# Second copy of the token-table entries and slots for the last four batches, with the scatter counts that go with it

A Trainium2 kernel in raw Bass, reviewed for correctness before it was run.

## The reference

~~~python
import numpy as np
import jax
import jax.numpy as jnp
def _softmax(x, axis=-1):
    return jax.nn.softmax(x, axis=axis)
def _gelu(x):
    return jax.nn.gelu(x, approximate=True)
def _silu(x):
    return jax.nn.silu(x)
def _sigmoid(x):
    return jax.nn.sigmoid(x)
def _layernorm(x, axis=-1, eps=1e-05):
    m = jnp.mean(x, axis=axis, keepdims=True)
    v = jnp.var(x, axis=axis, keepdims=True)
    return (x - m) / jnp.sqrt(v + eps)
def _scatter_add(tgt, idx, src, axis=0):
    return tgt.at[idx].add(src)
def _segment_sum(src, seg, n):
    return jax.ops.segment_sum(src, seg, n)
kernel_name = 'mk_xattn_ffn_d1_seqx_r4_78f309'
def setup_inputs(seed: int=0):
    np.random.seed(seed)
    _w = jnp.asarray
    def _rec_inputs():
        import jax
        import jax.numpy as jnp
        _rk = jax.random.key(seed)
        x = 7.22e-05 + 1 * jax.random.normal(jax.random.fold_in(_rk, 1), (8, 256, 256), jnp.float32)
        _lenS = 256 - jax.random.randint(jax.random.fold_in(_rk, 7), (8,), 0, max(1, 256 // 4) + 1, jnp.int32)
        _lenS2 = 256 - jax.random.randint(jax.random.fold_in(_rk, 8), (8,), 0, max(1, 256 // 4) + 1, jnp.int32)
        _ctx_1024P = jax.random.normal(jax.random.fold_in(_rk, 11), (8, 16, 256), jnp.float32)
        _ctx_1024c = jax.random.dirichlet(jax.random.fold_in(_rk, 511), 0.3 * jnp.ones((16,), jnp.float32), (8, 256))
        _ctx_1024t = jnp.einsum('bsk,bkd->bsd', _ctx_1024c, _ctx_1024P)
        _ctx_1024t = _ctx_1024t * jax.lax.rsqrt(jnp.mean(jnp.square(_ctx_1024t)) + 1e-12) * 0.953939
        ctx_1024 = 4.13588e-05 + 0.999923 * (_ctx_1024t + 0.3 * jax.random.normal(jax.random.fold_in(_rk, 611), (8, 256, 256), jnp.float32))
        return (x, ctx_1024)
    x, ctx_1024 = _rec_inputs()
    def _L0_xattn_setup():
        import jax, jax.numpy as jnp
        import numpy as np
        D_MODEL = 256
        key = jax.random.key(seed)
        ks = jax.random.split(key, 11)
        B, S, D = (4, 512, D_MODEL)
        scale = 1.0 / np.sqrt(D)
        inp = {'query': jax.random.normal(ks[0], (B, S, D), dtype=jnp.float32), 'key': jax.random.normal(ks[1], (B, S, D), dtype=jnp.float32), 'value': jax.random.normal(ks[2], (B, S, D), dtype=jnp.float32), 'Wq': jax.random.normal(ks[3], (D, D), dtype=jnp.float32) * scale, 'bq': jnp.zeros((D,), dtype=jnp.float32), 'Wk': jax.random.normal(ks[4], (D, D), dtype=jnp.float32) * scale, 'bk': jnp.zeros((D,), dtype=jnp.float32), 'Wv': jax.random.normal(ks[5], (D, D), dtype=jnp.float32) * scale, 'bv': jnp.zeros((D,), dtype=jnp.float32), 'Wo': jax.random.normal(ks[6], (D, D), dtype=jnp.float32) * scale, 'bo': jnp.zeros((D,), dtype=jnp.float32)}
        return inp
    _L0_xattn_all = _L0_xattn_setup()
    _L0_xattn_in = {k: v for k, v in _L0_xattn_all.items() if k in ('Wq', 'bq', 'Wk', 'bk', 'Wv', 'bv', 'Wo', 'bo')}
    del _L0_xattn_all
    def _L0_ffn_setup():
        import jax, jax.numpy as jnp
        import numpy as np
        NUM_EXPERTS = 8
        TOP_K = 2
        MOE_DIM = 512
        def _moe_forward(x, moe_router, moe_w13, moe_w2):
            b, s, d = x.shape
            x_flat = x.reshape(b * s, d)
            router_logits = jnp.einsum('td,de->te', x_flat, moe_router)
            topk_logits, topk_idx = jax.lax.top_k(router_logits, TOP_K)
            topk_weights = jax.nn.softmax(topk_logits, axis=-1).astype(x.dtype)
            tokens = x_flat.shape[0]
            expert_ids = topk_idx.reshape(tokens * TOP_K)
            dispatch_weights = topk_weights.reshape(tokens * TOP_K)
            sort_idx = jnp.argsort(expert_ids, axis=0)
            token_ids = jnp.arange(tokens * TOP_K, dtype=jnp.int32) // TOP_K
            token_ids_sort = token_ids[sort_idx]
            x_sort = x_flat[token_ids_sort]
            w_sort = dispatch_weights[sort_idx].astype(x_flat.dtype)
            group_sizes = jnp.bincount(expert_ids, length=NUM_EXPERTS).astype(jnp.int32)
            w13_out = jax.lax.ragged_dot(x_sort, moe_w13, group_sizes)
            gate, up = jnp.split(w13_out, [MOE_DIM], axis=-1)
            hidden = jax.nn.silu(gate) * up
            out_dispatch = jax.lax.ragged_dot(hidden, moe_w2, group_sizes)
            out_flat = jnp.zeros_like(x_flat).at[token_ids_sort].add(out_dispatch * w_sort[:, None], mode='drop')
            return out_flat.reshape(b, s, d)
        key = jax.random.key(seed)
        k1, k2, k3, k4 = jax.random.split(key, 4)
        B, S, D = (4, 512, 256)
        x = jax.random.normal(k1, (B, S, D), dtype=jnp.float32)
        moe_router = jax.random.normal(k2, (D, NUM_EXPERTS), dtype=jnp.float32) * 0.02
        moe_w13 = jax.random.normal(k3, (NUM_EXPERTS, D, 2 * MOE_DIM), dtype=jnp.float32) * 0.02
        moe_w2 = jax.random.normal(k4, (NUM_EXPERTS, MOE_DIM, D), dtype=jnp.float32) * 0.02
        return {'x': x, 'moe_router': moe_router, 'moe_w13': moe_w13, 'moe_w2': moe_w2}
    _L0_ffn_all = _L0_ffn_setup()
    _L0_ffn_in = {k: v for k, v in _L0_ffn_all.items() if k in ('moe_router', 'moe_w13', 'moe_w2')}
    del _L0_ffn_all
    return {'x': x, 'ctx_1024': ctx_1024, 'L0_xattn_Wq': _L0_xattn_in['Wq'], 'L0_xattn_bq': _L0_xattn_in['bq'], 'L0_xattn_Wk': _L0_xattn_in['Wk'], 'L0_xattn_bk': _L0_xattn_in['bk'], 'L0_xattn_Wv': _L0_xattn_in['Wv'], 'L0_xattn_bv': _L0_xattn_in['bv'], 'L0_xattn_Wo': _L0_xattn_in['Wo'], 'L0_xattn_bo': _L0_xattn_in['bo'], 'L0_ffn_moe_router': _L0_ffn_in['moe_router'], 'L0_ffn_moe_w13': _L0_ffn_in['moe_w13'], 'L0_ffn_moe_w2': _L0_ffn_in['moe_w2']}
def reference(x, ctx_1024, L0_xattn_Wq, L0_xattn_bq, L0_xattn_Wk, L0_xattn_bk, L0_xattn_Wv, L0_xattn_bv, L0_xattn_Wo, L0_xattn_bo, L0_ffn_moe_router, L0_ffn_moe_w13, L0_ffn_moe_w2):
    import jax
    import jax.numpy as jnp
    def _L0_xattn_ref(query, key, value, Wq, bq, Wk, bk, Wv, bv, Wo, bo):
        import jax, jax.numpy as jnp
        import numpy as np
        D_MODEL = 256
        d_model = query.shape[-1]
        q = jnp.einsum('bsd,ed->bse', query, Wq) + bq
        k = jnp.einsum('bsd,ed->bse', key, Wk) + bk
        v = jnp.einsum('bsd,ed->bse', value, Wv) + bv
        scores = jnp.einsum('bqe,bke->bqk', q, k) / jnp.sqrt(jnp.asarray(d_model, q.dtype))
        attn = jax.nn.softmax(scores, axis=-1)
        out = jnp.einsum('bqk,bke->bqe', attn, v)
        out = jnp.einsum('bqe,fe->bqf', out, Wo) + bo
        return out
    def _L0_ffn_ref(x, moe_router, moe_w13, moe_w2):
        import jax, jax.numpy as jnp
        import numpy as np
        NUM_EXPERTS = 8
        TOP_K = 2
        MOE_DIM = 512
        def _moe_forward(x, moe_router, moe_w13, moe_w2):
            b, s, d = x.shape
            x_flat = x.reshape(b * s, d)
            router_logits = jnp.einsum('td,de->te', x_flat, moe_router)
            topk_logits, topk_idx = jax.lax.top_k(router_logits, TOP_K)
            topk_weights = jax.nn.softmax(topk_logits, axis=-1).astype(x.dtype)
            tokens = x_flat.shape[0]
            expert_ids = topk_idx.reshape(tokens * TOP_K)
            dispatch_weights = topk_weights.reshape(tokens * TOP_K)
            sort_idx = jnp.argsort(expert_ids, axis=0)
            token_ids = jnp.arange(tokens * TOP_K, dtype=jnp.int32) // TOP_K
            token_ids_sort = token_ids[sort_idx]
            x_sort = x_flat[token_ids_sort]
            w_sort = dispatch_weights[sort_idx].astype(x_flat.dtype)
            group_sizes = jnp.bincount(expert_ids, length=NUM_EXPERTS).astype(jnp.int32)
            w13_out = jax.lax.ragged_dot(x_sort, moe_w13, group_sizes)
            gate, up = jnp.split(w13_out, [MOE_DIM], axis=-1)
            hidden = jax.nn.silu(gate) * up
            out_dispatch = jax.lax.ragged_dot(hidden, moe_w2, group_sizes)
            out_flat = jnp.zeros_like(x_flat).at[token_ids_sort].add(out_dispatch * w_sort[:, None], mode='drop')
            return out_flat.reshape(b, s, d)
        return _moe_forward(x, moe_router, moe_w13, moe_w2)
    x = x + _L0_xattn_ref(_layernorm(x, axis=-1), ctx_1024, ctx_1024, L0_xattn_Wq, L0_xattn_bq, L0_xattn_Wk, L0_xattn_bk, L0_xattn_Wv, L0_xattn_bv, L0_xattn_Wo, L0_xattn_bo)
    x = x + _L0_ffn_ref(_layernorm(x, axis=-1), L0_ffn_moe_router, L0_ffn_moe_w13, L0_ffn_moe_w2)
    return x
_drawn_inputs = setup_inputs
def setup_inputs(seed=0):
    import zlib
    import numpy as np
    out = dict(_drawn_inputs(seed))
    spreads = {'L0_xattn_bq': (0.0, 0.451),
     'L0_xattn_bk': (0.0, 0.8),
     'L0_xattn_bv': (0.0, 0.1),
     'L0_xattn_bo': (0.0, 0.1)}
    factors = {'L0_ffn_moe_router': 4.456, 'L0_ffn_moe_w13': 3.799, 'L0_ffn_moe_w2': 3.81}
    for name, (base, spread) in spreads.items():
        noise = np.random.default_rng([zlib.crc32(name.encode()), seed]).standard_normal(out[name].shape)
        drawn = base * np.exp(spread * noise) if base else spread * noise
        out[name] = jnp.asarray(drawn.astype(out[name].dtype))
    for name, factor in factors.items():
        out[name] = (out[name] * factor).astype(out[name].dtype)
    return out
~~~

## The kernel before

This version passed the check below.

Parts that the change does not touch are left out, as marked.

~~~python
from contextlib import ExitStack
import concourse.bass as bass
from concourse import mybir
F32 = mybir.dt.float32
F32R = mybir.dt.float32r
BF16 = mybir.dt.bfloat16
I32 = mybir.dt.int32
U32 = mybir.dt.uint32
ALU = mybir.AluOpType
ACT = mybir.ActivationFunctionType
AX_X = mybir.AxisListType.X
P = 128
EPS = 1e-5
TOP = 2
def at_least(engine, semaphore, count):
    if not (isinstance(count, int) and count <= 0):
        engine.wait_ge(semaphore, count)
def own(engine, semaphore):
    engine.wait_ge(semaphore, 1)
def xattn_moe(nc, x, ctx_in, wq, bq, wk, bk, wv, bv, wo, bo, router, w13, w2, out):
    B, S, D = x.shape
    NE, _, F2 = w13.shape
    F = F2 // 2
    T = B * S
    KD = D // P
    KF = F // P
    NS = S // P
    NBLK = (TOP * T + NE * (P - 1)) // P
    NMETA = NBLK + 1
    ROWS = NE * T
    SCALE = float(D) ** -0.5
    assert KD == 2 and NS == 2 and S == 256 and F == 512 and out.shape[0] == T + P
    xn_dram = nc.dram_tensor("xn_dram", (T + P, D), F32).ap()
    table = nc.dram_tensor("token_table", (ROWS + P, 2), I32).ap()
    with ExitStack() as ctx:
        def sb(name, shape, dt=F32):
            return ctx.enter_context(nc.sbuf_tensor(name, shape, dt))
        def bank(name):
            return ctx.enter_context(nc.psum_tensor(name, [P, 512], F32))
        def sem(name):
            return ctx.enter_context(nc.semaphore(name))
# ... lines 42 to 48 left out
        ones_b = sb("ones_b", [P, P], BF16)
        expert_no = sb("expert_no", [P, NS, TOP, NE])
        expert_row = sb("expert_row", [P, NS, NE])
        block_edge = sb("block_edge", [P, NE, T // P])
# ... lines 53 to 59 left out
        small = sb("small", [P, 2 * KD + 1])
        bvo = sb("bvo", [P, D])
        x_ln = sb("x_ln", [P, NS, D])
        x_res = sb("x_res", [P, NS, D])
        c_turn = sb("c_turn", [P, NS, D])
        c_val = sb("c_val", [P, NS, D])
        xn = sb("xn", [P, NS, D])
        xnT = sb("xnT", [P, KD, S])
        cT = sb("cT", [P, KD, S])
        qT = sb("qT", [P, KD, S])
        probs = sb("probs", [P, NS, S])
        pT = sb("pT", [P, NS, S])
        zT = sb("zT", [P, KD, S])
        x1 = sb("x1", [P, NS, D])
        xn2 = sb("xn2", [P, NS, D])
        x2T = sb("x2T", [P, KD, S])
        zero_f = x_res[:, 0, :]
        spare = x_res[:, 1, :].bitcast(I32).rearrange("p (c w) -> p c w", w=2)
        wq_sb, wk_sb, wv_sb, wo_sb, woT = probs, pT, zT, x1, xn2
        bq_wide, bv_wide = (x2T[:, n, :].rearrange("p (k c) -> p k c", k=KD) for n in range(2))
        st = sb("st", [P, 2, NS, 6])
        mv = sb("mv", [P, 2, NS, 2])
        rstd = sb("rstd", [P, 2, NS])
        var_eps = sb("var_eps", [P, 2, NS])
        smax = sb("smax", [P, NS])
        full_max = sb("full_max", [P, NS])
        nbias = sb("nbias", [P, NS])
        rowsum = sb("rowsum", [P, NS])
        rinv = sb("rinv", [P, NS])
        qbk = sb("qbk", [P, NS])
        logits = sb("logits", [P, NS, NE])
        top_v = sb("top_v", [P, NS, 8])
        top_i = sb("top_i", [P, NS, 8], U32)
        top_f = sb("top_f", [P, NS, TOP])
        onehot = sb("onehot", [P, NS, TOP, NE])
        member = sb("member", [P, NS, NE], BF16)
        so_far = sb("so_far", [P, NE], BF16)
        pos = sb("pos", [P, NS, NE])
        picked = sb("picked", [P, NS, TOP, NE])
        slot_f = sb("slot_f", [P, NS, TOP])
        slot = sb("slot", [P, NS, TOP], I32)
        gap = sb("gap", [P, NS])
        egap = sb("egap", [P, NS])
        egap1 = sb("egap1", [P, NS])
        entry = sb("entry", [P, NS, TOP, 2], I32)
        entry_f = entry[:].bitcast(F32)
        cnt = sb("cnt", [P, NE])
        over = xn[:, 0, 0:NE * (T // P)].rearrange("p (e n) -> p e n", e=NE)
        nblk = sb("nblk", [P, NE])
        ends = sb("ends", [P, NE])
        done, done_n = (z[:].rearrange("p k d -> p (k d)")[:, 0:NMETA * NE].rearrange("p (b e) -> p b e", b=NMETA)
                        for z in (cT, qT))
        blk_e = sb("blk_e", [P, NMETA])
        blk_s = sb("blk_s", [P, NMETA])
        blk_j = sb("blk_j", [P, NMETA])
        blk_r = sb("blk_r", [P, NMETA])
        meta = sb("meta", [P, 2, NMETA], I32)
        tab_g = sb("tab_g", [P, 2, 2], I32)
        tab_s = sb("tab_s", [P, 2, 2], I32)
        xgT_hi = sb("xgT_hi", [P, KD, P], F32R)
        xgT_lo = sb("xgT_lo", [P, KD, P], F32R)
        xg, y = c_turn, x_ln
        sg, h = (z[:].rearrange("p k d -> p (k d)") for z in (xnT, probs))
        hT = zT[:].rearrange("p k (j c) -> p (k j) c", c=P)
        banks = [bank(f"bank{n}") for n in range(8)]
        X, C, Q, SC, PT, Z, O, M = banks
        G, U, XG, HT, Y = banks[:5]
        s_wq, s_wk, s_wv, s_wo, s_small = (sem(f"s_{n}") for n in ("wq", "wk", "wv", "wo", "small"))
        s_xl, s_xs, s_raw, s_hi, s_lo = (sem(f"s_{n}") for n in ("xl", "xs", "raw", "hi", "lo"))
        s_w2 = sem("s_w2")
        s_rooms = [sem("s_room_early"), sem("s_room_late")]
        s_zeroed, s_filled = sem("s_zeroed"), sem("s_filled")
        s_const, s_pre, s_wide, s_spare = (sem(f"s_{n}") for n in ("const", "pre", "wide", "spare"))
        s_fold, s_folded = sem("s_fold"), sem("s_folded")
        s_xn, s_xnT, s_XT, s_CT, s_cT, s_cturn, s_cval = (
            sem(f"s_{n}") for n in ("xn", "xnT", "XT", "CT", "cT", "cturn", "cval"))
        s_Q, s_qT, s_QB, s_qbk, s_S, s_max, s_nb, s_exp, s_rinv = (
            sem(f"s_{n}") for n in ("Q", "qT", "QB", "qbk", "S", "max", "nb", "exp", "rinv"))
        s_PT, s_pT, s_Z, s_zT, s_O, s_x1, s_xb = (
            sem(f"s_{n}") for n in ("PT", "pT", "Z", "zT", "O", "x1", "xb"))
        s_st1, s_ve1, s_rs1, s_st2, s_ve2, s_rs2, s_xn2, s_X2, s_x2T = (
            sem(f"s_{n}") for n in ("st1", "ve1", "rs1", "st2", "ve2", "rs2", "xn2", "X2", "x2T"))
        s_bn1, s_bn2 = sem("s_bn1"), sem("s_bn2")
        s_store_x1, s_store_xn = sem("s_store_x1"), sem("s_store_xn")
        s_L, s_log, s_topv, s_topi, s_topf, s_gap, s_egap, s_eg1, s_hot, s_mem, s_acc = (
            sem(f"s_{n}") for n in ("L", "log", "topv", "topi", "topf", "gap", "egap", "eg1", "hot", "mem", "acc"))
        s_POS, s_pos, s_pick, s_slotf, s_slot, s_w0, s_w1, s_tok, s_scat = (
            sem(f"s_{n}") for n in ("POS", "pos", "pick", "slotf", "slot", "w0", "w1", "tok", "scat"))
        s_CNT, s_m, s_meta = sem("s_CNT"), sem("s_m"), sem("s_meta")
        s_tabg = [sem(f"s_tabg{n}") for n in range(2)]
        s_tabs = [sem(f"s_tabs{n}") for n in range(2)]
        s_gath = [sem(f"s_gath{n}") for n in range(2)]
        s_XG, s_xgh, s_xgl, s_G, s_U, s_silu, s_h, s_HT, s_hT, s_Y, s_y, s_add = (
            sem(f"s_{n}") for n in ("XG", "xgh", "xgl", "G", "U", "silu", "h", "HT", "hT", "Y", "y", "add"))
        x_v = x.rearrange("b (s p) d -> b p s d", p=P)
        c_v = ctx_in.rearrange("b (s p) d -> b p s d", p=P)
        w13_v = w13.rearrange("e (k p) f -> (e k) p f", p=P)
        w2_v = w2.rearrange("e (k p) d -> e p k d", p=P)
        rows_v = out[0:T].rearrange("(b s p) d -> b p s d", p=P, s=NS)
        xn_v = xn_dram[0:T].rearrange("(b s p) d -> b p s d", p=P, s=NS)
        def part(i):
            if not isinstance(i, int):
                return True, True, True, True
            return -1 <= i < B - 1, 0 <= i < B, 1 <= i <= B, 2 <= i <= B + 1
        def batches(engine, step):
            for i in range(-1, 3):
                step(i)
            with engine.Fori(3, B - 2) as i:
                step(i)
            for i in range(B - 2, B + 2):
                step(i)
        EARLY, LATE = B + 4, B + 6
        rooms = {EARLY: (c_val, pT), LATE: (bT, xnT)}
        assert NE * KD == LATE + 2
        def at_end(i):
            return EARLY + 1 if isinstance(i, int) and i == B + 1 else i + 3
        def through_raw(n):
            return n - sum(n > m for m in rooms) if isinstance(n, int) else n
        def halves_of(n):
            if isinstance(n, int) and n in rooms:
                return [(room[:].rearrange("p a d -> p (a d)"), c * F, F) for c, room in enumerate(rooms[n])]
            return [(w13_raw[:], 0, F2)]
        def blocks(engine, step):
            for b in range(3):
                step(0, b)
            with engine.Fori(1, (NBLK - 3) // 2) as j:
                step(j, 1)
                step(j, 2)
            for b in range(NBLK - 2, NBLK + 1):
                step(0, b)
        assert NBLK % 2 == 1
        block = ctx.enter_context(nc.Block())
        @block.sync
        def _(sp):
            def kp(w):
                return w.rearrange("(k p) d -> p k d", p=P)
            def norm_operand(b):
                at_least(sp, s_xn, b)
                sp.dma_start(x_ln[:], x_v[b]).then_inc(s_xl, 16)
            def turn_operand(b):
                at_least(sp, s_CT, b)
                sp.dma_start(c_turn[:], c_v[b]).then_inc(s_cturn, 16)
            def raw(n):
                free = n - 1 if isinstance(n, int) and n - 1 in rooms else n
                at_least(sp, s_lo, free)
                sp.dma_start(w13_raw[:], w13_v[n]).then_inc(s_raw, 16)
            def raw_in_rooms(n, used, count):
                sp.wait_ge(used, count)
                for src, at, cols in halves_of(n):
                    sp.dma_start(src, w13_v[n][:, at:at + cols]).then_inc(s_rooms[n == LATE], 16)
            sp.dma_start(wq_sb[:], kp(wq)).then_inc(s_wq, 16)
            sp.dma_start(wk_sb[:], kp(wk)).then_inc(s_wk, 16)
# ... lines 212 to 225 left out
            sp.wait_ge(s_spare, 2)
            sp.dma_start(table[0:ROWS].rearrange("(p c) w -> p (c w)", p=P),
                         spare.rearrange("p c w -> p (c w)")).then_inc(s_filled, 16)
            sp.dma_start(table[ROWS:ROWS + P].rearrange("(a c) w -> a (c w)", a=1),
                         spare[0:1].rearrange("p c w -> p (c w)")).then_inc(s_filled, 16)
            turn_operand(1)
            raw(1)
            raw(2)
            def step(i):
                nxt, cur, prev, prev2 = part(i)
                p = i - 1
                more = not isinstance(i, int) or i < B - 2
                if more and cur:
                    norm_operand(i + 2)
# ... lines 240 to 242 left out
                if more and cur:
                    turn_operand(i + 2)
                if not isinstance(i, int) or i >= 0:
                    raw(at_end(i))
                if isinstance(i, int) and i == B:
                    raw_in_rooms(EARLY, s_Z, B)
                    raw_in_rooms(LATE, s_Q, B)
                if cur:
                    sp.dma_start(w2_sb[:, bass.ds(i * (KF * D), KF * D)].rearrange("p (k d) -> p k d", k=KF),
                                 w2_v[i]).then_inc(s_w2, 16)
                if prev:
# ... lines 254 to 266 left out
            def first_row(j, c):
                return sp.value_load(meta[0:1, 1, bass.ds(2 * j + c, 1)], min_val=0, max_val=ROWS)
            def rows_gather(j, c):
                r = first_row(j, c)
                sp.dma_start(tab_g[:, c % 2, :], table[bass.ds(r, P), :]).then_inc(s_tabg[c % 2], 16)
            def rows_scatter(j, c):
                r = first_row(j, c)
                sp.dma_start(tab_s[:, c % 2, :], table[bass.ds(r, P), :]).then_inc(s_tabs[c % 2], 16)
            sp.wait_ge(s_meta, 1)
            sp.wait_ge(s_scat, 16 * B * NS * TOP)
            rows_gather(0, 0)
            rows_gather(0, 1)
            def load_rows(j, c):
                b = 2 * j + c
                if not isinstance(b, int) or b + 2 < NBLK:
                    sp.wait_ge(s_gath[c % 2], 16 * (j + c // 2 + 1))
                    rows_gather(j, c + 2)
                if not isinstance(b, int) or b < NBLK:
                    at_least(sp, s_add, 16 * (b - 1))
                    rows_scatter(j, c)
# ... lines 287 to 291 left out
        def _(act):
# ... lines 293 to 295 left out
            def high(n):
                if isinstance(n, int) and n in rooms:
                    act.wait_ge(s_rooms[n == LATE], 32)
                else:
                    act.wait_ge(s_raw, 16 * (through_raw(n) + 1))
                for src, at, cols in halves_of(n):
                    w = nc.scalar.activation(w13_hi[:, bass.ds(n * F2 + at, cols)], src, ACT.Copy)
                w.then_inc(s_hi, 1)
            high(0)
            folded(1, bT[:].rearrange("p k d -> p (k d)"), Z[:])
            def step(i):
# ... lines 307 to 329 left out
                if prev2:
                    act.wait_ge(s_gap, pp + 1)
                    nc.scalar.activation(egap[:], gap[:], ACT.Exp).then_inc(s_egap, 1)
                if cur:
                    act.wait_ge(s_PT, i + 1)
# ... lines 335 to 343 left out
                if isinstance(i, int) and i == -1:
                    folded(4, mvo[:].rearrange("p k d -> p (k d)"), SC[:])
                if not isinstance(i, int) or i >= 0:
                    high(at_end(i))
                if cur:
# ... lines 349 to 354 left out
            high(LATE)
            high(LATE + 1)
            def expert(j, c):
                b = 2 * j + c
                cur = not isinstance(b, int) or b < NBLK
                nxt = not isinstance(b, int) or b + 1 < NBLK
                if cur:
                    act.wait_ge(s_G, b + 1)
                    at_least(act, s_h, b)
                    nc.scalar.activation(sg, G[:], ACT.Silu).then_inc(s_silu, 1)
                if nxt:
                    act.wait_ge(s_XG, b + 2)
                    nc.scalar.activation(xgT_hi[:].rearrange("p k d -> p (k d)"), XG[:, 0:D], ACT.Copy).then_inc(s_xgh, 1)
                if not isinstance(b, int) or b >= 1:
                    act.wait_ge(s_Y, b)
                    act.wait_ge(s_tabs[(c + 1) % 2], 16 * (j + (c - 1) // 2 + 1))
                    at_least(act, s_add, 16 * (b - 2))
                    q = (c + 1) % 2
                    nc.scalar.activation(y[:, q, :], Y[:, 0:D], ACT.Copy,
                                         scale=tab_s[:, q, 1:2].bitcast(F32)).then_inc(s_y, 1)
            act.wait_ge(s_XG, 1)
            nc.scalar.activation(xgT_hi[:].rearrange("p k d -> p (k d)"), XG[:, 0:D], ACT.Copy).then_inc(s_xgh, 1)
            blocks(act, expert)
        @block.gpsimd
        def _(pool):
            g = nc.gpsimd
            g.memset(ident[:], 0.0).then_inc(s_const, 1)
            g.memset(before[:], 1.0).then_inc(s_const, 1)
            pool.wait_ge(s_const, 2)
            g.affine_select(out=ident[:], in_=ident[:], compare_op=ALU.not_equal, fill=1.0, base=0,
                            pattern=[[-1, P]], channel_multiplier=1).then_inc(s_const, 1)
            g.affine_select(out=before[:], in_=before[:], compare_op=ALU.is_gt, fill=0.0, base=0,
                            pattern=[[1, P]], channel_multiplier=-1).then_inc(s_const, 1)
            g.iota(spare[:, :, 0], [[1, P]], base=T, channel_multiplier=0).then_inc(s_spare, 1)
            g.memset(spare[:, :, 1], 0).then_inc(s_spare, 1)
            kw = dict(channel_multiplier=0, allow_small_or_imprecise_dtypes=True)
            g.iota(expert_no[:], [[0, NS], [0, TOP], [1, NE]], base=0, **kw).then_inc(s_const, 1)
            g.iota(expert_row[:], [[0, NS], [T, NE]], base=0, **kw).then_inc(s_const, 1)
            g.iota(block_edge[:], [[0, NE], [P, T // P]], base=0, **kw).then_inc(s_const, 1)
            g.iota(block_no[:], [[1, NMETA], [0, NE]], base=0, **kw).then_inc(s_const, 1)
            g.iota(entry[:, :, :, 0], [[P, NS], [0, TOP]], base=-S, channel_multiplier=1).then_inc(s_tok, 1)
            def rstd_of(which, s_in, s_eps, s_out, count):
                pool.wait_ge(s_in, count)
                g.tensor_scalar(var_eps[:, which, :], mv[:, which, :, 1], EPS, None, ALU.add).then_inc(s_eps, 1)
                pool.wait_ge(s_eps, count)
                g.tensor_tensor(rstd[:, which, :], var_eps[:, which, :], minus_half[:], ALU.pow).then_inc(s_out, 1)
            pool.wait_ge(s_pre, 2)
            rstd_of(0, s_st1, s_ve1, s_rs1, 1)
            def step(i):
                nxt, cur, prev, prev2 = part(i)
                n, p, pp = i + 1, i - 1, i - 2
                more = not isinstance(i, int) or i < B - 2
                if more:
                    rstd_of(0, s_st1, s_ve1, s_rs1, i + 3)
                if prev:
                    rstd_of(1, s_st2, s_ve2, s_rs2, p + 1)
                if cur:
                    pool.wait_ge(s_xs, 16 * (i + 1))
                    if isinstance(i, int):
                        pool.wait_ge(s_folded, 5)
                    for s in range(NS):
                        g.tensor_tensor(x_res[:, s, :], x_res[:, s, :], bvo[:], ALU.add).then_inc(s_xb, 1)
                if isinstance(i, int) and i == 1:
                    pool.wait_ge(s_filled, 32)
                if prev2:
                    pool.wait_ge(s_tok, 2 * pp + 2)
                    pool.wait_ge(s_slot, pp + 1)
                    pool.wait_ge(s_w1, pp + 1)
                    own(pool, s_const)
                    for s in range(NS):
                        for k in range(TOP):
                            g.indirect_dma_start(
                                out=table[:, :], out_offset=bass.IndirectOffsetOnAxis(ap=slot[:, s, k:k + 1], axis=0),
                                in_=entry[:, s, k, :], in_offset=None).then_inc(s_scat, 16)
            batches(pool, step)
            def gather(j, c):
                q = c % 2
                pool.wait_ge(s_tabg[q], 16 * (j + c // 2 + 1))
                own(pool, s_const)
                g.indirect_dma_start(
                    out=xg[:, q, :], out_offset=None, in_=xn_dram[:, :],
                    in_offset=bass.IndirectOffsetOnAxis(ap=tab_g[:, q, 0:1], axis=0)).then_inc(s_gath[q], 16)
            pool.wait_ge(s_store_xn, 16 * B)
            pool.wait_ge(s_store_x1, 16 * B)
            pool.wait_ge(s_zeroed, 32)
            gather(0, 0)
            gather(0, 1)
            def expert(j, c):
                b = 2 * j + c
                if not isinstance(b, int) or b + 2 < NBLK:
                    pool.wait_ge(s_XG, b + 1)
                    gather(j, c + 2)
                if not isinstance(b, int) or b >= 1:
                    q = (c + 1) % 2
                    pool.wait_ge(s_y, b)
                    at_least(pool, s_add, 16 * (b - 1))
                    own(pool, s_const)
                    g.indirect_dma_start(
                        out=out[:, :], out_offset=bass.IndirectOffsetOnAxis(ap=tab_s[:, q, 0:1], axis=0),
                        in_=y[:, q, :], in_offset=None, compute_op=ALU.add).then_inc(s_add, 16)
            blocks(pool, expert)
        @block.vector
        def _(dve):
            v = nc.vector
            v.memset(zero_f, 0.0).then_inc(s_pre, 1)
            v.memset(ones_f[:], 1.0).then_inc(s_wide, 1)
            v.memset(ones_b[:], 1.0).then_inc(s_wide, 1)
            v.memset(so_far[:], 0.0).then_inc(s_acc, 1)
            v.memset(minus_half[:], -0.5).then_inc(s_pre, 1)
            def norm_stats(which, src, s_bn, s_out, count):
                for s in range(NS):
                    v.bn_stats(st[:, which, s, :], src(s)).then_inc(s_bn, 1)
                for s in range(NS):
                    dve.wait_ge(s_bn, NS * (count - 1) + s + 1)
# ... lines 469 to 471 left out
            def norm_in_stats(b):
                dve.wait_ge(s_xl, 16 * (b + 1))
                at_least(dve, s_xn, b)
                norm_stats(0, lambda s: x_ln[:, s, :], s_bn1, s_st1, b + 1)
            def norm_in(b):
                dve.wait_ge(s_rs1, b + 1)
                at_least(dve, s_XT, b)
                for s in range(NS):
                    w = v.tensor_scalar(xn[:, s, :], x_ln[:, s, :], mv[:, 0, s, 0:1], rstd[:, 0, s:s + 1],
                                        ALU.subtract, ALU.mult)
                w.then_inc(s_xn, 1)
            norm_in_stats(0)
            norm_in(0)
            dve.wait_ge(s_small, 80)
            dve.wait_ge(s_wide, 2)
            for k in range(KD):
                v.tensor_scalar(bq_wide[:, k, :], ones_f[:], bias_col[:, 0, k:k + 1], None, ALU.mult).then_inc(s_wide, 1)
                v.tensor_scalar(bv_wide[:, k, :], ones_f[:], bias_col[:, 2, k:k + 1], None, ALU.mult).then_inc(s_wide, 1)
            def low(n):
                dve.wait_ge(s_hi, n + 1)
                for src, first, cols in halves_of(n):
                    at = bass.ds(n * F2 + first, cols)
                    w = v.tensor_tensor(w13_lo[:, at], src, w13_hi[:, at].bitcast(F32), ALU.subtract)
                w.then_inc(s_lo, 1)
            def rows(pp):
                dve.wait_ge(s_POS, pp + 1)
                v.tensor_tensor(pos[:].rearrange("p s e -> p (s e)"), M[:, 64:64 + NS * NE],
                                expert_row[:].rearrange("p s e -> p (s e)"), ALU.add).then_inc(s_pos, 1)
                dve.wait_ge(s_acc, NS * pp + 1)
                for s in range(NS):
                    v.tensor_tensor(so_far[:], so_far[:], member[:, s, :], ALU.add).then_inc(s_acc, 1)
                    dve.wait_ge(s_acc, NS * pp + s + 2)
                dve.wait_ge(s_pos, pp + 1)
                for k in range(TOP):
                    w = v.tensor_tensor(picked[:, :, k, :], onehot[:, :, k, :], pos[:], ALU.mult)
                w.then_inc(s_pick, 1)
                dve.wait_ge(s_egap, pp + 1)
                v.tensor_scalar(egap1[:], egap[:], 1.0, None, ALU.add).then_inc(s_eg1, 1)
                dve.wait_ge(s_pick, pp + 1)
                v.tensor_reduce(slot_f[:], picked[:], AX_X, ALU.add).then_inc(s_slotf, 1)
                at_least(dve, s_scat, 16 * NS * TOP * pp)
                dve.wait_ge(s_tok, 2 * pp + 1)
                v.tensor_scalar(entry[:, :, :, 0], entry[:, :, :, 0], float(S), None, ALU.add).then_inc(s_tok, 2)
                dve.wait_ge(s_slotf, pp + 1)
                v.tensor_copy(slot[:], slot_f[:]).then_inc(s_slot, 1)
                dve.wait_ge(s_eg1, pp + 1)
                v.reciprocal(entry_f[:, :, 0, 1], egap1[:]).then_inc(s_w0, 1)
                dve.wait_ge(s_w0, pp + 1)
                v.tensor_tensor(entry_f[:, :, 1, 1], egap[:], entry_f[:, :, 0, 1], ALU.mult).then_inc(s_w1, 1)
            low(0)
            def step(i):
                nxt, cur, prev, prev2 = part(i)
                n, p, pp = i + 1, i - 1, i - 2
                more = not isinstance(i, int) or i < B - 2
                if isinstance(i, int) and i == B + 1:
                    low(EARLY)
                if cur:
                    dve.wait_ge(s_S, i + 1)
                    at_least(dve, s_nb, i)
                    v.tensor_reduce(smax[:], SC[:].rearrange("p (s k) -> p s k", s=NS), AX_X, ALU.max).then_inc(s_max, 1)
                    dve.wait_ge(s_max, 2 * i + 1)
                    dve.wait_ge(s_qbk, i + 1)
                    v.scalar_tensor_tensor(out=full_max[:], in0=smax[:], scalar=SCALE, in1=qbk[:],
                                           op0=ALU.mult, op1=ALU.add).then_inc(s_max, 1)
                    dve.wait_ge(s_max, 2 * i + 2)
                    at_least(dve, s_exp, NS * i)
                    v.tensor_tensor(nbias[:], qbk[:], full_max[:], ALU.subtract).then_inc(s_nb, 1)
                if more:
                    norm_in_stats(i + 2)
                if isinstance(i, int) and i == 0:
                    low(2)
                if prev2:
                    dve.wait_ge(s_L, pp + 1)
                    at_least(dve, s_topi, NS * pp)
                    v.tensor_copy(logits[:].rearrange("p s e -> p (s e)"), M[:, 0:NS * NE]).then_inc(s_log, 1)
                    dve.wait_ge(s_log, pp + 1)
                    own(dve, s_pre)
                    for s in range(NS):
                        v.max(top_v[:, s, :], logits[:, s, :]).then_inc(s_topv, 1)
                    for s in range(NS):
                        dve.wait_ge(s_topv, NS * pp + s + 1)
                        own(dve, s_pre)
                        v.max_index(top_i[:, s, :], top_v[:, s, :], logits[:, s, :]).then_inc(s_topi, 1)
                    v.tensor_tensor(gap[:], top_v[:, :, 1], top_v[:, :, 0], ALU.subtract).then_inc(s_gap, 1)
                    dve.wait_ge(s_topi, NS * pp + NS)
                    v.tensor_copy(top_f[:], top_i[:, :, 0:TOP]).then_inc(s_topf, 1)
                    dve.wait_ge(s_topf, pp + 1)
                    v.tensor_tensor(onehot[:], expert_no[:], top_f[:].unsqueeze(3).to_broadcast([P, NS, TOP, NE]),
                                    ALU.is_equal).then_inc(s_hot, 1)
                    dve.wait_ge(s_hot, pp + 1)
                    at_least(dve, s_acc, NS * pp + 1)
                    v.tensor_tensor(member[:], onehot[:, :, 0, :], onehot[:, :, 1, :], ALU.add).then_inc(s_mem, 1)
                if prev:
                    dve.wait_ge(s_O, p + 1)
# ... lines 566 to 569 left out
                    for s in range(NS):
                        w = v.scalar_tensor_tensor(out=x1[:, s, :], in0=O[:, s * D:(s + 1) * D], scalar=rinv[:, s:s + 1],
                                                   in1=x_res[:, s, :], op0=ALU.mult, op1=ALU.add)
                    w.then_inc(s_x1, 1)
                if nxt:
# ... lines 575 to 577 left out
                    v.tensor_scalar(qbk[:], M[:, 32:32 + NS], small[:, 2 * KD:2 * KD + 1], SCALE,
                                    ALU.add, ALU.mult).then_inc(s_qbk, 1)
                if prev:
                    dve.wait_ge(s_x1, p + 1)
# ... lines 582 to 584 left out
                if cur:
                    dve.wait_ge(s_exp, NS * (i + 1))
                    at_least(dve, s_x1, i)
                    v.reciprocal(rinv[:], rowsum[:]).then_inc(s_rinv, 1)
                tail = isinstance(i, int) and i == B
                if tail:
                    rows(pp)
                if prev:
                    dve.wait_ge(s_rs2, p + 1)
                    at_least(dve, s_store_xn, 16 * p)
                    for s in range(NS):
                        w = v.tensor_scalar(xn2[:, s, :], x1[:, s, :], mv[:, 1, s, 0:1], rstd[:, 1, s:s + 1],
                                            ALU.subtract, ALU.mult)
                    w.then_inc(s_xn2, 1)
                if prev2 and not tail:
                    rows(pp)
                if isinstance(i, int) and i == -1:
                    low(1)
                if not isinstance(i, int) or i >= 0:
                    low(at_end(i))
            batches(dve, step)
# ... lines 606 to 610 left out
            link(v.tensor_tensor(over, cnt[:].unsqueeze(2).to_broadcast([P, NE, T // P]), block_edge[:], ALU.is_gt), 2)
            link(v.tensor_reduce(nblk[:], over, AX_X, ALU.add), 3)
            link(v.tensor_tensor_scan(ends[:], ones_f[:, 0:NE], nblk[:], 0.0, ALU.mult, ALU.add), 4)
            link(v.tensor_tensor(done, block_no[:], ends[:].unsqueeze(1).to_broadcast([P, NMETA, NE]), ALU.is_ge), 5)
            link(v.tensor_tensor(done_n, done, nblk[:].unsqueeze(1).to_broadcast([P, NMETA, NE]), ALU.mult), 6)
            link(v.tensor_reduce(blk_e[:], done, AX_X, ALU.add), 7)
            link(v.tensor_reduce(blk_s[:], done_n, AX_X, ALU.add), 8)
            link(v.tensor_tensor(blk_j[:], block_no[:, :, 0], blk_s[:], ALU.subtract), 9)
            link(v.tensor_scalar(blk_j[:], blk_j[:], float(P), None, ALU.mult), 10)
            link(v.scalar_tensor_tensor(out=blk_r[:], in0=blk_e[:], scalar=float(T), in1=blk_j[:],
                                        op0=ALU.mult, op1=ALU.add), 11)
            link(v.tensor_scalar(meta[:, 0, :], blk_e[:], float(NE - 1), None, ALU.min), 12)
            v.tensor_scalar(meta[:, 1, :], blk_r[:], float(ROWS), None, ALU.min).then_inc(s_meta, 1)
            low(LATE)
            low(LATE + 1)
# ... lines 626 to 630 left out
            def expert(j, c):
                b = 2 * j + c
                if not isinstance(b, int) or b < NBLK:
                    dve.wait_ge(s_silu, b + 1)
                    dve.wait_ge(s_U, b + 1)
                    at_least(dve, s_HT, b)
                    v.tensor_tensor(h, sg, U[:], ALU.mult).then_inc(s_h, 1)
                    if not isinstance(b, int) or b + 1 < NBLK:
                        tokens_low(b + 1)
                    dve.wait_ge(s_HT, b + 1)
# ... lines 641 to 643 left out
        def _(pe):
            t = nc.tensor
            def turned(dst, src, cols):
                for s in range(src.shape[1]):
                    for k in range(cols):
                        w = t.transpose(dst[:, k * src.shape[1] * P + s * P:k * src.shape[1] * P + (s + 1) * P],
                                        src[:, s, k * P:(k + 1) * P], ident[:])
                return w
            def fold_biases():
                pe.wait_ge(s_small, 80)
# ... lines 654 to 687 left out
            def step(i):
# ... lines 689 to 710 left out
                if prev2:
                    pe.wait_ge(s_x2T, pp + 1)
                    at_least(pe, s_pos, pp)
                    if isinstance(i, int):
                        at_least(pe, s_qbk, min(n, B))
                    else:
                        pe.wait_ge(s_qbk, n)
                    for s in range(NS):
# ... lines 719 to 732 left out
                def project(m):
                    for k in range(KD):
                        w = t.matmul(Q[:, m * S:(m + 1) * S], bT[:, k, m * P:(m + 1) * P], xnT[:, k, :],
                                     start=(k == 0), stop=(k == KD - 1))
                    return w
                if nxt:
                    if isinstance(i, int) and i == -1:
# ... lines 740 to 794 left out
            def expert_of(j, c):
                return pe.value_load(meta[0:1, 0, bass.ds(2 * j + c, 1)], min_val=0, max_val=NE - 1)
            def up(dst, e, column):
                first = True
                for x_part, w_part in ((xgT_hi, w13_hi), (xgT_hi, w13_lo), (xgT_lo, w13_hi)):
                    for k in range(KD):
                        w = t.matmul(dst[:], x_part[:, k, :], w_part[:, bass.ds(e * (KD * F2) + (k * F2 + column), F)],
                                     start=first, stop=(x_part is xgT_lo and k == KD - 1))
                        first = False
                return w
            def expert(j, c):
                b = 2 * j + c
                if not isinstance(b, int) or b < NBLK:
                    e = expert_of(j, c)
                    pe.wait_ge(s_xgl, b + 1)
# ... lines 810 to 812 left out
                    up(U, e, F).then_inc(s_U, 1)
                if not isinstance(b, int) or b + 1 < NBLK:
                    turn_tokens(j, c + 1)
                if not isinstance(b, int) or b >= 1:
                    e = expert_of(j, c - 1)
                    pe.wait_ge(s_hT, b)
                    at_least(pe, s_y, b - 1)
                    for k in range(KF):
                        w = t.matmul(Y[:, 0:D], hT[:, k, :], w2_sb[:, bass.ds(e * (KF * D) + k * D, D)],
                                     start=(k == 0), stop=(k == KF - 1))
                    w.then_inc(s_Y, 1)
                if not isinstance(b, int) or b < NBLK:
                    pe.wait_ge(s_h, b + 1)
                    for k in range(KF):
# ... lines 827 to 829 left out
_INS = ["x", "ctx_1024", "L0_xattn_Wq", "L0_xattn_bq", "L0_xattn_Wk", "L0_xattn_bk", "L0_xattn_Wv", "L0_xattn_bv",
        "L0_xattn_Wo", "L0_xattn_bo", "L0_ffn_moe_router", "L0_ffn_moe_w13", "L0_ffn_moe_w2"]
def kernel(**inputs):
# ... lines 833 to 838 left out
    for name in _INS:
        a = _np.ascontiguousarray(inputs[name])
        arrays[f"in_{name}_dram"] = a
        args.append(nc.dram_tensor(f"in_{name}_dram", a.shape, _mybir.dt.from_np(a.dtype), kind="ExternalInput").ap())
    shape = inputs["x"].shape
    tokens = shape[0] * shape[1]
    args.append(nc.dram_tensor("out_0_dram", (tokens + 128, shape[2]), _mybir.dt.float32, kind="ExternalOutput").ap())
    xattn_moe(nc, *args)
    r = _run(nc, [arrays], core_ids=[0])
    return r.results[0]["out_0_dram"][:tokens].reshape(shape)
~~~

## The change

The token-table scatter of a batch reads `entry` and `slot`, so the Vector engine had to wait for the previous batch's scatter before it could fill them again. The change gives both tiles a second half and alternates halves over the last four batches, where the loop is unrolled and the batch number is known. Each refill there waits only for the scatter that last used its own half, and the token number advances by the matching number of batches. The looped batches keep one half and the old wait.

~~~diff
--- before.py
+++ after.py
@@ -96,13 +96,13 @@
         so_far = sb("so_far", [P, NE], BF16)
         pos = sb("pos", [P, NS, NE])
         picked = sb("picked", [P, NS, TOP, NE])
         slot_f = sb("slot_f", [P, NS, TOP])
-        slot = sb("slot", [P, NS, TOP], I32)
+        slot = sb("slot", [P, 2, NS, TOP], I32)
         gap = sb("gap", [P, NS])
         egap = sb("egap", [P, NS])
         egap1 = sb("egap1", [P, NS])
-        entry = sb("entry", [P, NS, TOP, 2], I32)
+        entry = sb("entry", [P, 2, NS, TOP, 2], I32)
         entry_f = entry[:].bitcast(F32)
         cnt = sb("cnt", [P, NE])
         over = xn[:, 0, 0:NE * (T // P)].rearrange("p (e n) -> p e n", e=NE)
         nblk = sb("nblk", [P, NE])
@@ -167,8 +167,12 @@
             with engine.Fori(3, B - 2) as i:
                 step(i)
             for i in range(B - 2, B + 2):
                 step(i)
+        def entry_of(pp):
+            if not isinstance(pp, int) or pp < 4:
+                return 0, 1
+            return (pp + 1) % 2, (5 if pp == 4 else 2)
         EARLY, LATE = B + 4, B + 6
         rooms = {EARLY: (c_val, pT), LATE: (bT, xnT)}
         assert NE * KD == LATE + 2
         def at_end(i):
@@ -391,9 +395,10 @@
             g.iota(expert_no[:], [[0, NS], [0, TOP], [1, NE]], base=0, **kw).then_inc(s_const, 1)
             g.iota(expert_row[:], [[0, NS], [T, NE]], base=0, **kw).then_inc(s_const, 1)
             g.iota(block_edge[:], [[0, NE], [P, T // P]], base=0, **kw).then_inc(s_const, 1)
             g.iota(block_no[:], [[1, NMETA], [0, NE]], base=0, **kw).then_inc(s_const, 1)
-            g.iota(entry[:, :, :, 0], [[P, NS], [0, TOP]], base=-S, channel_multiplier=1).then_inc(s_tok, 1)
+            g.iota(entry[:, 0, :, :, 0], [[P, NS], [0, TOP]], base=-S, channel_multiplier=1).then_inc(s_tok, 1)
+            g.iota(entry[:, 1, :, :, 0], [[P, NS], [0, TOP]], base=-S, channel_multiplier=1).then_inc(s_tok, 1)
             def rstd_of(which, s_in, s_eps, s_out, count):
                 pool.wait_ge(s_in, count)
                 g.tensor_scalar(var_eps[:, which, :], mv[:, which, :, 1], EPS, None, ALU.add).then_inc(s_eps, 1)
                 pool.wait_ge(s_eps, count)
@@ -416,17 +421,18 @@
                         g.tensor_tensor(x_res[:, s, :], x_res[:, s, :], bvo[:], ALU.add).then_inc(s_xb, 1)
                 if isinstance(i, int) and i == 1:
                     pool.wait_ge(s_filled, 32)
                 if prev2:
-                    pool.wait_ge(s_tok, 2 * pp + 2)
+                    q = entry_of(pp)[0]
+                    pool.wait_ge(s_tok, 2 * pp + 3)
                     pool.wait_ge(s_slot, pp + 1)
                     pool.wait_ge(s_w1, pp + 1)
                     own(pool, s_const)
                     for s in range(NS):
                         for k in range(TOP):
                             g.indirect_dma_start(
-                                out=table[:, :], out_offset=bass.IndirectOffsetOnAxis(ap=slot[:, s, k:k + 1], axis=0),
-                                in_=entry[:, s, k, :], in_offset=None).then_inc(s_scat, 16)
+                                out=table[:, :], out_offset=bass.IndirectOffsetOnAxis(ap=slot[:, q, s, k:k + 1], axis=0),
+                                in_=entry[:, q, s, k, :], in_offset=None).then_inc(s_scat, 16)
             batches(pool, step)
             def gather(j, c):
                 q = c % 2
                 pool.wait_ge(s_tabg[q], 16 * (j + c // 2 + 1))
@@ -508,17 +514,19 @@
                 dve.wait_ge(s_egap, pp + 1)
                 v.tensor_scalar(egap1[:], egap[:], 1.0, None, ALU.add).then_inc(s_eg1, 1)
                 dve.wait_ge(s_pick, pp + 1)
                 v.tensor_reduce(slot_f[:], picked[:], AX_X, ALU.add).then_inc(s_slotf, 1)
-                at_least(dve, s_scat, 16 * NS * TOP * pp)
-                dve.wait_ge(s_tok, 2 * pp + 1)
-                v.tensor_scalar(entry[:, :, :, 0], entry[:, :, :, 0], float(S), None, ALU.add).then_inc(s_tok, 2)
+                q, back = entry_of(pp)
+                at_least(dve, s_scat, 16 * NS * TOP * (pp - back + 1))
+                dve.wait_ge(s_tok, 2 * pp + 2)
+                v.tensor_scalar(entry[:, q, :, :, 0], entry[:, q, :, :, 0], float(S * back), None,
+                                ALU.add).then_inc(s_tok, 2)
                 dve.wait_ge(s_slotf, pp + 1)
-                v.tensor_copy(slot[:], slot_f[:]).then_inc(s_slot, 1)
+                v.tensor_copy(slot[:, q], slot_f[:]).then_inc(s_slot, 1)
                 dve.wait_ge(s_eg1, pp + 1)
-                v.reciprocal(entry_f[:, :, 0, 1], egap1[:]).then_inc(s_w0, 1)
+                v.reciprocal(entry_f[:, q, :, 0, 1], egap1[:]).then_inc(s_w0, 1)
                 dve.wait_ge(s_w0, pp + 1)
-                v.tensor_tensor(entry_f[:, :, 1, 1], egap[:], entry_f[:, :, 0, 1], ALU.mult).then_inc(s_w1, 1)
+                v.tensor_tensor(entry_f[:, q, :, 1, 1], egap[:], entry_f[:, q, :, 0, 1], ALU.mult).then_inc(s_w1, 1)
             low(0)
             def step(i):
                 nxt, cur, prev, prev2 = part(i)
                 n, p, pp = i + 1, i - 1, i - 2
~~~

## The check

The check is the build for the chip, then a run in the instruction-level simulator with its race detector on. The run must end, and the outputs must be finite and agree with the reference within bounds. The ways it can end:

A. it passes
B. a data race: two accesses to the same memory (SBUF, PSUM or DRAM) that nothing orders, a PSUM bank conflict among them
C. a semaphore race: a wait that different increments can meet, or an increment or clear that is not ordered with a wait and can change what the wait sees
D. deadlock or hang: instructions wait on each other for ever, whether the build finds the cycle, the simulator stops, or the run times out
E. NaN or inf turns up in an output or on the way
F. wrong values: finite, but they differ from the reference by more than the check allows
G. a read of memory that was never written or still holds another tile's data, or an access out of bounds
H. the build refuses the kernel: no space, an operand or instruction that the hardware rules do not allow, or a check of the builder such as low-precision accumulation
I. the chip stops the program with an error

## The review, before the run

With B = 8, `batches` gives pp = 0 (unrolled), pp = 1..3 (inside `Fori`, not an int), then pp = 4..7 (unrolled). `entry_of` returns (0,1) for pp = 0..3, then (1,5), (0,2), (1,2), (0,2).

**Token numbers.** Both halves start at -S.
- Half 0 goes 0, S, 2S, 3S for pp = 0..3, then 5S at pp = 5 and 7S at pp = 7.
- Half 1 goes -S + 5S = 4S at pp = 4, then 6S at pp = 6.

All are correct and small enough for exact fp32 arithmetic.

**`s_tok`.** Two iotas now raise it to 2. The Vector engine waits for `2 * pp + 2` and adds 2, reaching 2pp+4. The pool waits for `2 * pp + 3`, which only that batch's addition can reach. At pp = 0 the wait for 2 covers both iotas. Half 1's first use at pp = 4 is therefore ordered after its iota. Safe.

**Shapes and initialisation.** `entry_f[:, q, :, 0, 1]` is [P, NS]. `slot[:, q]` matches `slot_f`. `entry[:, q, s, k, :]` is still two words per partition. Both words of half 1 are written before its first scatter. The pool and Vector engine use the same q for each pp. Safe.

**Space.** The two tiles grow by 48 bytes per partition. SBUF is well filled, but this is little.

**Other temporaries.** `slot_f`, `egap1` and `picked` stay single. The Vector engine both writes and reads them, with its own waits on `s_pick`, `s_slotf`, `s_eg1` and `s_w0` between. `egap` is rewritten only after the next `s_gap`, which follows `rows(pp)`. Safe.

**Table writes.** Scatters of neighbouring batches can now overlap in DRAM time. Their rows are distinct, and the four scatters of one batch were already unordered with each other. The final `sp.wait_ge(s_scat, 16 * B * NS * TOP)` asks for the full 512, so it is unambiguous.

**`s_scat`, the place that deserves the least trust.** Each batch issues four indirect DMAs, 64 counts in all, on this one semaphore. Before the change, the Vector engine waited for 64·pp before refilling. The pool could not issue batch pp until all earlier scatters had landed, so only one batch was ever in flight and every wait asked for everything issued.

The new wait is `at_least(dve, s_scat, 16 * NS * TOP * (pp - back + 1))`.
- pp = 4: 64·0, so the wait is dropped. After `s_tok`, `s_slot` and `s_w1`, the pool may issue batch 4's four scatters while batch 3's are still running. No visible pool wait in that step concerns `s_scat`.
- pp = 5: waits for 256, meant as "batches 0..3 have landed". Up to 320 counts may have been issued by then. Batch 4's increments can stand in for missing ones of batch 3.
- pp = 6: waits for 320 with batch 5 possibly in flight. pp = 7: waits for 384 with batch 6 possibly in flight.

Sharing the pool queue does not settle this. The Trainium skill ("DMA: Bandwidth & Descriptors") says each of the 16 engines posts its own +1, that nothing orders DMAs across engines, and that two DMAs in flight on one semaphore can satisfy the earlier one's count too soon.

At pp = 5 the Vector engine then rewrites `entry[:, 0]` and `slot[:, 0]`, which batch 3's scatters may still be reading. That is a data hazard behind the wait, but the ambiguous wait comes first.

The rest of the kernel avoids this pattern. `s_tabg`, `s_tabs` and `s_gath` are split by parity, and `s_rooms` is two semaphores. `s_add` admits one scatter at a time. A matching repair would be one `s_scat` per half, each waited for in full.

**Deadlock.** Waits only became weaker, and every target is reachable.

**Remaining doubt.** The check might treat DMAs of one queue as finishing in order. Then 256 would identify batch 3 and the version would pass.

Chances: A 21%, B 12%, C 60%, D 1%, E 1%, F 2%, G 1%, H 2%, I 0%.

Forecast: C

## The result

The version failed with a semaphore race.

~~~text
SemaphoreRace: DVE (I-1585) waits for semaphore $176 s_scat >= 256, which can be met by Pool (I-852) (incremented it to 208), Pool (I-855) (incremented it to 224), Pool (I-858) (incremented it to 240), Pool (I-861) (incremented it to 256) and also by Pool (I-878) (incremented it to 272), Pool (I-881) (incremented it to 288), Pool (I-884) (incremented it to 304), Pool (I-887) (incremented it to 320): on hardware the wait may pass after either.
~~~

## The repair

A later version passed the same check. Against the failing version:

~~~diff
--- before.py
+++ after.py
@@ -137,20 +137,21 @@
             sem(f"s_{n}") for n in ("Q", "qT", "QB", "qbk", "S", "max", "nb", "exp", "rinv"))
         s_PT, s_pT, s_Z, s_zT, s_O, s_x1, s_xb = (
             sem(f"s_{n}") for n in ("PT", "pT", "Z", "zT", "O", "x1", "xb"))
         s_st1, s_ve1, s_rs1, s_st2, s_ve2, s_rs2, s_xn2, s_X2, s_x2T = (
             sem(f"s_{n}") for n in ("st1", "ve1", "rs1", "st2", "ve2", "rs2", "xn2", "X2", "x2T"))
         s_bn1, s_bn2 = sem("s_bn1"), sem("s_bn2")
         s_store_x1, s_store_xn = sem("s_store_x1"), sem("s_store_xn")
         s_L, s_log, s_topv, s_topi, s_topf, s_gap, s_egap, s_eg1, s_hot, s_mem, s_acc = (
             sem(f"s_{n}") for n in ("L", "log", "topv", "topi", "topf", "gap", "egap", "eg1", "hot", "mem", "acc"))
-        s_POS, s_pos, s_pick, s_slotf, s_slot, s_w0, s_w1, s_tok, s_scat = (
-            sem(f"s_{n}") for n in ("POS", "pos", "pick", "slotf", "slot", "w0", "w1", "tok", "scat"))
+        s_POS, s_pos, s_pick, s_slotf, s_slot, s_w0, s_w1, s_tok = (
+            sem(f"s_{n}") for n in ("POS", "pos", "pick", "slotf", "slot", "w0", "w1", "tok"))
+        s_scat = [sem(f"s_scat{n}") for n in range(2)]
         s_CNT, s_m, s_meta = sem("s_CNT"), sem("s_m"), sem("s_meta")
         s_tabg = [sem(f"s_tabg{n}") for n in range(2)]
         s_tabs = [sem(f"s_tabs{n}") for n in range(2)]
         s_gath = [sem(f"s_gath{n}") for n in range(2)]
         s_XG, s_xgh, s_xgl, s_G, s_U, s_silu, s_h, s_HT, s_hT, s_Y, s_y, s_add = (
             sem(f"s_{n}") for n in ("XG", "xgh", "xgl", "G", "U", "silu", "h", "HT", "hT", "Y", "y", "add"))
         x_v = x.rearrange("b (s p) d -> b p s d", p=P)
         c_v = ctx_in.rearrange("b (s p) d -> b p s d", p=P)
         w13_v = w13.rearrange("e (k p) f -> (e k) p f", p=P)
@@ -164,20 +165,21 @@
         def batches(engine, step):
             for i in range(-1, 3):
                 step(i)
             with engine.Fori(3, B - 2) as i:
                 step(i)
             for i in range(B - 2, B + 2):
                 step(i)
         def entry_of(pp):
             if not isinstance(pp, int) or pp < 4:
-                return 0, 1
-            return (pp + 1) % 2, (5 if pp == 4 else 2)
+                return 0, pp, 1
+            turn = pp - 4
+            return (turn + 1) % 2, turn // 2 + (0 if turn % 2 == 0 else 4), (5 if pp == 4 else 2)
         EARLY, LATE = B + 4, B + 6
         rooms = {EARLY: (c_val, pT), LATE: (bT, xnT)}
         assert NE * KD == LATE + 2
         def at_end(i):
             return EARLY + 1 if isinstance(i, int) and i == B + 1 else i + 3
         def through_raw(n):
             return n - sum(n > m for m in rooms) if isinstance(n, int) else n
         def halves_of(n):
             if isinstance(n, int) and n in rooms:
@@ -271,19 +273,20 @@
             def first_row(j, c):
                 return sp.value_load(meta[0:1, 1, bass.ds(2 * j + c, 1)], min_val=0, max_val=ROWS)
             def rows_gather(j, c):
                 r = first_row(j, c)
                 sp.dma_start(tab_g[:, c % 2, :], table[bass.ds(r, P), :]).then_inc(s_tabg[c % 2], 16)
             def rows_scatter(j, c):
                 r = first_row(j, c)
                 sp.dma_start(tab_s[:, c % 2, :], table[bass.ds(r, P), :]).then_inc(s_tabs[c % 2], 16)
             sp.wait_ge(s_meta, 1)
-            sp.wait_ge(s_scat, 16 * B * NS * TOP)
+            for q in range(2):
+                sp.wait_ge(s_scat[q], 16 * NS * TOP * (entry_of(B - 1 - q)[1] + 1))
             rows_gather(0, 0)
             rows_gather(0, 1)
             def load_rows(j, c):
                 b = 2 * j + c
                 if not isinstance(b, int) or b + 2 < NBLK:
                     sp.wait_ge(s_gath[c % 2], 16 * (j + c // 2 + 1))
                     rows_gather(j, c + 2)
                 if not isinstance(b, int) or b < NBLK:
                     at_least(sp, s_add, 16 * (b - 1))
@@ -425,19 +428,19 @@
                     q = entry_of(pp)[0]
                     pool.wait_ge(s_tok, 2 * pp + 3)
                     pool.wait_ge(s_slot, pp + 1)
                     pool.wait_ge(s_w1, pp + 1)
                     own(pool, s_const)
                     for s in range(NS):
                         for k in range(TOP):
                             g.indirect_dma_start(
                                 out=table[:, :], out_offset=bass.IndirectOffsetOnAxis(ap=slot[:, q, s, k:k + 1], axis=0),
-                                in_=entry[:, q, s, k, :], in_offset=None).then_inc(s_scat, 16)
+                                in_=entry[:, q, s, k, :], in_offset=None).then_inc(s_scat[q], 16)
             batches(pool, step)
             def gather(j, c):
                 q = c % 2
                 pool.wait_ge(s_tabg[q], 16 * (j + c // 2 + 1))
                 own(pool, s_const)
                 g.indirect_dma_start(
                     out=xg[:, q, :], out_offset=None, in_=xn_dram[:, :],
                     in_offset=bass.IndirectOffsetOnAxis(ap=tab_g[:, q, 0:1], axis=0)).then_inc(s_gath[q], 16)
             pool.wait_ge(s_store_xn, 16 * B)
@@ -509,20 +512,20 @@
                     dve.wait_ge(s_acc, NS * pp + s + 2)
                 dve.wait_ge(s_pos, pp + 1)
                 for k in range(TOP):
                     w = v.tensor_tensor(picked[:, :, k, :], onehot[:, :, k, :], pos[:], ALU.mult)
                 w.then_inc(s_pick, 1)
                 dve.wait_ge(s_egap, pp + 1)
                 v.tensor_scalar(egap1[:], egap[:], 1.0, None, ALU.add).then_inc(s_eg1, 1)
                 dve.wait_ge(s_pick, pp + 1)
                 v.tensor_reduce(slot_f[:], picked[:], AX_X, ALU.add).then_inc(s_slotf, 1)
-                q, back = entry_of(pp)
-                at_least(dve, s_scat, 16 * NS * TOP * (pp - back + 1))
+                q, before_this, back = entry_of(pp)
+                at_least(dve, s_scat[q], 16 * NS * TOP * before_this)
                 dve.wait_ge(s_tok, 2 * pp + 2)
                 v.tensor_scalar(entry[:, q, :, :, 0], entry[:, q, :, :, 0], float(S * back), None,
                                 ALU.add).then_inc(s_tok, 2)
                 dve.wait_ge(s_slotf, pp + 1)
                 v.tensor_copy(slot[:, q], slot_f[:]).then_inc(s_slot, 1)
                 dve.wait_ge(s_eg1, pp + 1)
                 v.reciprocal(entry_f[:, q, :, 0, 1], egap1[:]).then_inc(s_w0, 1)
                 dve.wait_ge(s_w0, pp + 1)
                 v.tensor_tensor(entry_f[:, q, :, 1, 1], egap[:], entry_f[:, q, :, 0, 1], ALU.mult).then_inc(s_w1, 1)
~~~

## Which parts matter

Each of these was run through the same check:

- only the part of the repair at lines 173 to 174 (from `return 0, 1`) of the failing version: was refused by the build ("ValueError: too many values to unpack (expected 2) /   line 614, in _: batches(dve, step) /   line 166, in batches: step(i)")
- only the part of the repair at lines 518 to 519 (from `q, back = entry_of(pp)`) of the failing version: was refused by the build ("ValueError: not enough values to unpack (expected 3, got 2) /   line 613, in _: batches(dve, step) /   line 166, in batches: step(i)")
- the repair without its part at lines 173 to 174 (from `return 0, 1`) of the failing version: was refused by the build ("ValueError: not enough values to unpack (expected 3, got 2) /   line 615, in _: batches(dve, step) /   line 167, in batches: step(i)")
- the repair without its part at lines 518 to 519 (from `q, back = entry_of(pp)`) of the failing version: was refused by the build ("ValueError: too many values to unpack (expected 2) /   line 616, in _: batches(dve, step) /   line 167, in batches: step(i)")

## Why

**The fault.** Every token-table scatter raises the one semaphore `s_scat`. A batch issues NS·TOP = 4 scatters of 16 counts each, so 64 counts. In issue order, batch 3 takes the count from 192 to 256 and batch 4 from 256 to 320. The new refill wait is `at_least(dve, s_scat, 16 * NS * TOP * (pp - back + 1))`, which at pp = 5 to 7 asks for less than may have been issued by then.

**Order of events.**
- At pp = 4, `entry_of` gives (1, 5). The target is 64·0, and `at_least` emits no wait. The Vector engine fills half 1 without waiting for batch 3.
- The pool then waits for `s_tok`, `s_slot`, `s_w1` and its own `s_const`, none of which tells of a scatter. It may issue batch 4's scatters while batch 3's are still running.
- At pp = 5, `entry_of` gives (0, 2) and the target is 64·4 = 256, meant as "batches 0 to 3 have landed". By then 320 counts may have been issued.

The message reads the same way. The increments to 208, 224, 240 and 256 are batch 3's four scatters, and those to 272, 288, 304 and 320 are batch 4's. The wait for 256 can be met with part of each group.

The waits at pp = 6 (320, with up to 384 issued) and pp = 7 (384, with up to 448) have the same shape. The message names only the wait for 256.

The version before the change waited for 64·pp. That was everything issued so far, so no later scatter could stand in.

**What the repair does.** It makes `s_scat` a list of two, raises `s_scat[q]` for the half a scatter reads, and waits for `16 * NS * TOP * before_this` on that semaphore. `before_this` is the number of earlier batches on the same half.
- Half 0 serves batches 0, 1, 2, 3, 5 and 7. The wait is 256 at pp = 5 and 320 at pp = 7.
- Half 1 serves batches 4 and 6. The wait is dropped at pp = 4 and is 64 at pp = 6.

Each target equals all that has been issued on that semaphore, because the next scatter from that half follows the refill. This is a cure: the wait now proves what it was meant to prove, and the halves still overlap. The load queue's final wait becomes 384 on half 0 and 128 on half 1, 512 together as before.

The new count in `entry_of` is needed along with the split. The old formula on `s_scat[1]` would ask for 320 at pp = 6, where only 64 had been issued, and would never be met (not run).

The token advance (`back`), the doubled tiles, the second iota and the `s_tok` counts are unchanged by the repair, so they are not the cause.

**What the part runs show.** All four were refused by the build with unpacking errors, because `entry_of` and its caller must agree on two or three values. They say only that these two parts go together. They do not test the semaphore split alone.

The evidence does not show whether the simulator's data-race check would also have objected to the refill of half 0.

## On a chip

Yes, it could do harm. The Trainium skill ("DMA: Bandwidth & Descriptors") says the 16 engines post their counts independently, and it records a trn2 program in which two DMAs in flight on one semaphore let a wait pass before the earlier one had landed. Here one engine lagging by one scatter while another runs one ahead still sums to 256, and the Vector engine would then overwrite `entry` and `slot` half 0 while batch 3's scatters may still have to read `entry`; how often that would happen is not shown.

## The review in hindsight

The forecast was right, and so was the cause. The deciding step was to compare each new target with the most that could have been issued by then, rather than with the batch it was named after: "pp = 5: waits for 256, meant as "batches 0..3 have landed". Up to 320 counts may have been issued by then." Those are the numbers in the message.

Two supporting steps made it firm. One was to see that pp = 4 loses its wait altogether, so that a second batch can be in flight for the first time. The other was to refuse the shared pool queue as an ordering. The suggested repair, one `s_scat` per half with each waited for in full, is what the later version does.

One small inaccuracy: "Waits only became weaker" is not exact, since both `s_tok` targets rose by one. The review's own `s_tok` count had already shown that the second iota supplies it, so the deadlock verdict stands.

## What to carry to other kernels

When a buffer read by DMAs is doubled so that two rounds may be in flight, check whether their completion semaphore was doubled too. For each wait, compare its target with the most that can have been issued on that semaphore by then; if more can have been issued than the target, and the later DMA was issued without waiting for the earlier ones to land, it can stand in for an earlier one. With one semaphore per half, recount every target per half, the final wait included, because a count over all rounds no longer fits.
